# A change to a kernel

A Trainium2 kernel in Tile for eight cores. Each change is traced through the code before it is run; then its result is given, and at the end why.

## The inputs

From the reference program:

~~~python
kernel_name = 'mk_conv_preact_d1_conv_nchw256_336103'
~~~

The reference program's inputs, by name, type and shape, before any split over the cores:

~~~text
x: bfloat16 [32, 256, 56, 56]
L0_conv_qk_w: bfloat16 [512, 256]
L0_conv_v_w: bfloat16 [256, 256]
~~~

## The kernel

This version passes the check below.

~~~python
import concourse.bass as bass
from concourse import mybir
from concourse.libnrt import PhysicalAddress, get_dma_mask_from_physical
from concourse.masks import make_identity
from concourse.replica_groups import logical_to_physical_core_id
BF = mybir.dt.bfloat16
F32 = mybir.dt.float32
AF = mybir.ActivationFunctionType
OP = mybir.AluOpType
POOL = mybir.EngineType.Pool
NIMG = 4
HW = 3136
EPS = 1e-5
SCALE = 64 ** (-0.5)
def input_shard_spec():
    return {}
class Main:
    def __init__(self, tc, ins, outs):
        self.tc, self.nc = tc, tc.nc
        self.x, self.wqk, self.wv = ins["x"], ins["L0_conv_qk_w"], ins["L0_conv_v_w"]
        self.out = outs[0]
    def pools(self, es):
        tc = self.tc
        e = es.enter_context
        self.cst = e(tc.sbuf_pool(name="cst", bufs=1))
        self.xp = e(tc.sbuf_pool(name="xp", bufs=2))
        self.up = e(tc.sbuf_pool(name="up", bufs=2))
        self.vp = e(tc.sbuf_pool(name="vp", bufs=3))
        self.np_ = e(tc.sbuf_pool(name="natp", bufs=4))
        self.pp = e(tc.sbuf_pool(name="pp", bufs=9))
        self.sp = e(tc.sbuf_pool(name="sp", bufs=2))
        self.ps_s = e(tc.psum_pool(name="ps_s", bufs=1))
        self.ps_ro = e(tc.psum_pool(name="ps_ro", bufs=2))
        self.ps_pv = e(tc.psum_pool(name="ps_pv", bufs=2))
        self.dram = e(tc.tile_pool(name="dram", bufs=1, space=bass.MemoryType.DRAM))
    def consts(self):
        nc, cst = self.nc, self.cst
        self.ident = cst.tile([128, 128], BF, name="ident")
        make_identity(nc, self.ident[:])
        self.G = cst.tile([128, 128], F32, name="G")
        nc.vector.memset(self.G[:], 0.125)
        g3 = self.G[:].rearrange("p (g e) -> p g e", e=8)
        nc.gpsimd.affine_select(
            out=g3, in_=g3, compare_op=OP.is_ge, fill=0.0, base=0,
            pattern=[[-8, 16], [0, 8]], channel_multiplier=1,
        )
        nc.gpsimd.affine_select(
            out=g3, in_=g3, compare_op=OP.is_ge, fill=0.0, base=7,
            pattern=[[8, 16], [0, 8]], channel_multiplier=-1,
        )
        self.nhalf = cst.tile([128, 2], F32, name="nhalf")
        nc.vector.memset(self.nhalf[:], -0.5)
        self.Z = cst.tile([128, 80], BF, name="Z")
        nc.vector.memset(self.Z[:], 0.0)
        nc.vector.memset(self.Z[:, 15:16], 1.0)
        self.Z0 = cst.tile([128, 64], BF, name="Z0")
        nc.vector.memset(self.Z0[:], 0.0)
        nc.vector.memset(self.Z0[:, 0:1], 1.0)
        nc.vector.memset(self.Z0[:, 16:64], 1.0)
        self.B = cst.tile([128, 16, 64], BF, name="B")
        nc.vector.tensor_tensor(
            out=self.B[:],
            in0=self.ident[:, 0:16].unsqueeze(2).to_broadcast([128, 16, 64]),
            in1=self.ident[:, 64:80].unsqueeze(2).to_broadcast([128, 16, 64]),
            op=OP.add,
        )
    def weights(self):
        nc, cst = self.nc, self.cst
        raw = cst.tile([128, 6, 256], BF, name="wraw")
        nc.scalar.dma_start(out=raw[:, 0:4, :], in_=self.wqk.rearrange("(b p) c -> p b c", p=128))
        nc.scalar.dma_start(out=raw[:, 4:6, :], in_=self.wv.rearrange("(b p) c -> p b c", p=128))
        self.WT = cst.tile([128, 2, 768], BF, name="WT")
        for ct in range(2):
            for b in range(6):
                ps = self.ps_pv.tile([128, 1024], BF, name="pv")
                nc.tensor.transpose(ps[:, 0:128], raw[:, b, ct * 128:(ct + 1) * 128], self.ident[:])
                nc.scalar.copy(self.WT[:, ct, b * 128:(b + 1) * 128], ps[:, 0:128])
    def load(self, n):
        nc = self.nc
        xt = self.xp.tile([128, 2, HW], BF, name="xt")
        src = self.x[bass.ds(self.pid * NIMG + n, 1)].rearrange("o (t p) h w -> p (o t) (h w)", p=128)
        for ct in range(2):
            nc.sync.dma_start(out=xt[:, ct, :], in_=src[:, ct, :])
        return xt
    def norm_steps(self, xt, img):
        nc, sp = self.nc, self.sp
        bn = sp.tile([128, 2, 7, 6], F32, name="bn")
        mv = sp.tile([128, 2, 2], F32, name="mv")
        def stat(ct, a):
            nc.vector.bn_stats(bn[:, ct, a, :], xt[:, ct, a * 448:(a + 1) * 448])
        def finish():
            for ct in range(2):
                nc.vector.bn_aggr(mv[:, ct, :], bn[:, ct].rearrange("p a s -> p (a s)"))
            sq = sp.tile([128, 2, 1], F32, name="sq")
            nc.vector.tensor_tensor(out=sq[:], in0=mv[:, :, 0:1], in1=mv[:, :, 0:1], op=OP.mult)
            nc.vector.tensor_tensor(out=mv[:, :, 1:2], in0=mv[:, :, 1:2], in1=sq[:], op=OP.add)
            gp = self.ps_pv.tile([128, 512], F32, name="pv")
            nc.tensor.matmul(gp[:, 0:4], self.G[:], mv[:].rearrange("p a s -> p (a s)"), start=True, stop=True)
            gm = sp.tile([128, 2, 2], F32, name="gm")
            nc.vector.tensor_copy(gm[:].rearrange("p a s -> p (a s)"), gp[:, 0:4])
            var = sp.tile([128, 2, 1], F32, name="var")
            nc.vector.tensor_tensor(out=var[:], in0=gm[:, :, 0:1], in1=gm[:, :, 0:1], op=OP.mult)
            nc.vector.scalar_tensor_tensor(
                out=var[:], in0=gm[:, :, 1:2], scalar=EPS, in1=var[:], op0=OP.add, op1=OP.subtract
            )
            rs = sp.tile([128, 2, 1], F32, name="rs")
            nc.gpsimd.tensor_tensor(out=rs[:], in0=var[:], in1=self.nhalf[:].unsqueeze(2), op=OP.pow)
            nb = sp.tile([128, 2, 1], F32, name="nb")
            nc.vector.scalar_tensor_tensor(
                out=nb[:], in0=gm[:, :, 0:1], scalar=-1.0, in1=rs[:], op0=OP.mult, op1=OP.mult
            )
            img["xn"] = xn = self.xp.tile([128, 2, HW], BF, name="xn")
            for ct in range(2):
                nc.vector.tensor_scalar(
                    out=xn[:, ct, :], in0=xt[:, ct, :], scalar1=rs[:, ct, :], scalar2=nb[:, ct, :],
                    op0=OP.mult, op1=OP.add,
                )
        return [lambda ct=ct, a=a: stat(ct, a) for ct in range(2) for a in range(7)] + [finish]
    def proj_steps(self, u, img, order):
        nc, up = self.nc, self.up
        t = u["t"]
        for nm in ("q", "kr", "kc"):
            u[nm] = up.tile([128, HW], BF, name=nm)
        for nm in ("vr", "vc"):
            u[nm] = up.tile([128, HW + 16], BF, name=nm)
            nc.gpsimd.memset(u[nm][:, HW:HW + 16], 0.0)
        def step(which, a):
            ob = {"q": t, "k": 2 + t, "v": 4 + t}[which]
            ps = self.ps_pv.tile([128, 512], F32, name="pv")
            for ct in range(2):
                nc.tensor.matmul(
                    ps[:, 0:448], self.WT[:, ct, ob * 128:(ob + 1) * 128],
                    img["xn"][:, ct, a * 448:(a + 1) * 448], start=(ct == 0), stop=(ct == 1),
                )
            rem = lambda z: z[:, 0:HW].rearrange("p (i j a b) -> p a i j b", i=8, j=8, a=7)[:, a]
            def close(z, s):
                z5 = z[:, 0:HW].rearrange("p (i j a b) -> p i a j b", i=8, j=8, a=7)
                s4 = s.rearrange("p (r j b) -> p r j b", r=8, j=8)
                return (
                    (z5[:, a, a:7], s4[:, 0:7 - a]),
                    (z5[:, a + 1, 0:a + 1], s4[:, 7 - a:8]),
                )
            if which == "k":
                nc.scalar.activation(rem(u["kr"]), ps[:, 0:448].rearrange("p (i b j) -> p i j b", i=8, b=7), AF.Copy)
                for d, s in close(u["kc"], ps[:, 0:448]):
                    nc.scalar.activation(d, s, AF.Copy)
                return
            if which == "q":
                nc.scalar.activation(u["q"][:, a * 448:(a + 1) * 448], ps[:, 0:448], AF.Copy)
                return
            nat = self.np_.tile([128, 448], BF, name="nat")
            dst = nat[:]
            nc.scalar.activation(dst, ps[:, 0:448], AF.Relu)
            nc.gpsimd.tensor_copy(rem(u["vr"]), dst.rearrange("p (i b j) -> p i j b", i=8, b=7))
            for d, s in close(u["vc"], dst):
                nc.gpsimd.tensor_copy(d, s)
        return [lambda w=w, a=a: step(w, a) for w, a in order]
    def windows(self, u, kind, w):
        r, j = w
        o = (r * 8 + j) * 49
        x = "rc"[kind]
        k, v = u["k" + x][:, o:o + 49], u["v" + x][:, o:o + 64]
        if kind == 0:
            q = u["q"][:].rearrange("p (a i b j) -> p i j a b", a=7, i=8, b=7)[:, r, j]
        else:
            q = u["q"][:].rearrange("p (i a j b) -> p i j a b", i=8, a=7, j=8)[:, r, j]
        return q, k, v
    def vt_step(self, u, kind, b):
        nc = self.nc
        vt = self.vp.tile([128, 2, 8, 64], BF, name="vt")
        for h in range(2):
            ps = self.ps_pv.tile([128, 1024], BF, name="pv")
            for j in range(8):
                for c in range(2):
                    v = self.windows(u, kind, (2 * b + c, j))[2]
                    nc.tensor.transpose(
                        ps[64 * c:64 * c + 64, j * 64:(j + 1) * 64], v[64 * h:64 * h + 64],
                        self.ident[64 * h:64 * h + 64, 64 * h:64 * h + 64],
                    )
            dst = vt[:, h].rearrange("p j d -> p (j d)")
            if h == 0:
                nc.vector.tensor_copy(dst, ps[:, 0:512])
            else:
                nc.scalar.activation(dst, ps[:, 0:512], AF.Copy)
        u["vt", kind, b] = vt
    def s_step(self, u, kind, b):
        nc = self.nc
        S = self.S
        for j in range(8):
            for h in range(2):
                for c in range(2):
                    q, k, _ = self.windows(u, kind, (2 * b + c, j))
                    nc.tensor.matmul(
                        S[64 * c:64 * c + 49, h, j * 49:(j + 1) * 49], k[64 * h:64 * h + 64],
                        q[64 * h:64 * h + 64], start=True, stop=True, skip_group_check=True,
                    )
        P = self.pp.tile([128, 2, 392], BF, name="P")
        nc.scalar.activation(P[0:113], S[0:113, :, 0:392], AF.Exp, scale=SCALE)
        u["P", kind, b] = P
    def den_step(self, u, kind):
        nc = self.nc
        D = self.ps_ro.tile([128, 2, 512], F32, name="ro")
        for b in range(4):
            P = u["P", kind, b]
            for qt in range(4):
                i = qt * 4 + b
                for r in range(2):
                    for h in range(2):
                        first = b == 0 and qt == 0
                        sel = self.Z0[64 * r:64 * r + 49, :] if first else self.Z[64 * r:64 * r + 49, 15 - i:79 - i]
                        nc.tensor.matmul(
                            D[64 * h:64 * h + 64, r, 0:98], sel, P[64 * r:64 * r + 49, h, qt * 98:(qt + 1) * 98],
                            start=first, stop=(b == 3 and qt == 3),
                        )
        rec = self.sp.tile([128, 2, 98], BF, name="rec")
        nc.vector.reciprocal(rec[:], D[:, :, 0:98])
        u["rec", kind] = rec
    def rb_step(self, u, kind, b):
        nc = self.nc
        rec, P = u["rec", kind], u["P", kind, b]
        rb = self.ps_ro.tile([128, 2, 512], F32, name="ro")
        for qt in range(4):
            i = qt * 4 + b
            for h in range(2):
                for c in range(2):
                    nc.tensor.matmul(
                        rb[64 * c:64 * c + 64, h, qt * 98:(qt + 1) * 98], self.B[64 * h:64 * h + 64, i, :],
                        rec[64 * h:64 * h + 64, c, :], start=True, stop=True, skip_group_check=True,
                    )
        nc.vector.tensor_tensor(out=P[0:113], in0=P[0:113], in1=rb[0:113, :, 0:392], op=OP.mult)
    def av_step(self, u, kind, b):
        nc = self.nc
        P, vt = u["P", kind, b], u["vt", kind, b]
        o = self.ps_ro.tile([128, 2, 512], F32, name="ro")
        for j in range(8):
            for c in range(2):
                for h in range(2):
                    oc = o[64 * h:64 * h + 64, c, 0:392]
                    if kind == 0:
                        oc = oc.rearrange("p (a b j) -> p j a b", a=7, b=7)[:, j]
                    else:
                        oc = oc.rearrange("p (a j b) -> p j a b", a=7, j=8)[:, j]
                    nc.tensor.matmul(
                        oc, vt[64 * c:64 * c + 49, h, j, :], P[64 * c:64 * c + 49, h, j * 49:(j + 1) * 49],
                        start=True, stop=True, skip_group_check=True,
                    )
        first = kind == u["kinds"][0]
        src = u["xt"][:, u["t"], :] if first else u["tr"][:]
        dst = u["tr"][:] if first else u["to"][:]
        if kind == 0:
            v = "p (a i w) -> p i a w"
            src, dst = (z.rearrange(v, a=7, i=8)[:, 2 * b:2 * b + 2] for z in (src, dst))
            o3 = o[:, :, 0:392].rearrange("p c (a w) -> p c a w", a=7)
        else:
            src, dst = (z[:, 784 * b:784 * b + 784].rearrange("p (c f) -> p c f", c=2) for z in (src, dst))
            o3 = o[:, :, 0:392]
        nc.vector.tensor_tensor(out=dst, in0=o3, in1=src, op=OP.add)
    def send(self, u):
        nc, tc = self.nc, self.tc
        n, t = u["n"], u["t"]
        to = u["to"]
        land = self.land
        cc, sem = self.cc, self.cc.sems[n * 2 + t]
        for arm in tc.SwitchCoreId([POOL], n=128):
            r = arm.logical % 8
            l0 = arm.logical - r
            p0 = logical_to_physical_core_id(l0)
            pa = PhysicalAddress.from_phys(p0)
            if r == 0:
                if n == 0 and t == 0:
                    cc.wait_entry_barrier(synchronizes=[land[0, 0][:]])
                tot = sum(
                    bin(get_dma_mask_from_physical(logical_to_physical_core_id(l0 + s), p0)).count("1")
                    for s in range(1, 8)
                )
                cc.wait_inc(sem, tot, acquire=[land[n, t][:]])
            else:
                cc.remote_dma(
                    land[n, t][r - 1], to[:], remote_sem=sem, pid=pa.pnc, routing_id=pa.rid,
                    dma_engine_mask=get_dma_mask_from_physical(arm.pa.phys, p0),
                )
        with tc.If(self.pid == 0):
            src = land[n, t]
            nc.sync.dma_start(
                out=self.out[n, t * 128:(t + 1) * 128].rearrange("p h w -> p (h w)"), in_=to[:]
            )
            for s in range(1, 8):
                nc.sync.dma_start(
                    out=self.out[s * NIMG + n, t * 128:(t + 1) * 128].rearrange("p h w -> p (h w)"), in_=src[s - 1]
                )
    def run(self):
        from contextlib import ExitStack
        nc, tc = self.nc, self.tc
        with ExitStack() as es:
            es.enter_context(nc.allow_low_precision(reason="bf16 reciprocals of fp32 sums"))
            self.pools(es)
            self.pid = nc.sync.partition_id()
            self.S = self.ps_s.tile([128, 2, 512], F32, name="S")
            nc.vector.memset(self.S[:], 0.0)
            self.consts()
            self.land = {}
            for n in range(NIMG):
                for t in range(2):
                    self.land[n, t] = self.dram.tile([7, 128, HW], BF, name=f"land{n}{t}", addr_space="Local")
            self.cc = es.enter_context(tc.collective(
                replica_groups=[list(range(8))], shared_outs=[z[:] for z in self.land.values()], sems=8
            ))
            with tc.manual_schedule(engines={
                mybir.EngineType.PE, mybir.EngineType.Activation, mybir.EngineType.DVE, POOL
            }):
                self.body()
    def body(self):
        imgs = [{} for _ in range(NIMG)]
        imgs[0]["xt"] = self.load(0)
        self.weights()
        for s in self.norm_steps(imgs[0]["xt"], imgs[0]):
            s()
        units = [dict(n=n, t=t, kinds=(0, 1)) for n in range(NIMG) for t in range(2)]
        units[0]["kinds"] = (1, 0)
        by_chunk = [(w, a) for a in range(7) for w in ("k", "q", "v")]
        by_kind = [(w, a) for w in ("k", "q", "v") for a in range(7)]
        todo = self.proj_steps(units[0], imgs[0], by_chunk)
        for s in todo[0:6]:
            s()
        todo = todo[6:]
        stats = []
        batches = [(u, k, b) for u in units for k in u["kinds"] for b in range(4)]
        N = len(batches)
        for g in range(N + 7):
            if g < N:
                u, k, b = batches[g]
                it, ui = g % 8, g // 8
                n, t = u["n"], u["t"]
                if it == 0:
                    u["xt"] = imgs[n]["xt"]
                    u["tr"] = self.up.tile([128, HW], BF, name="tr")
                    u["to"] = self.up.tile([128, HW], BF, name="to")
                    if t == 0 and n + 1 < NIMG:
                        imgs[n + 1]["xt"] = self.load(n + 1)
                        stats = self.norm_steps(imgs[n + 1]["xt"], imgs[n + 1])
                    if ui > 0 and ui + 1 < len(units):
                        todo = self.proj_steps(units[ui + 1], imgs[units[ui + 1]["n"]], by_kind)
                if ui == 0 and it == 3:
                    todo = self.proj_steps(units[1], imgs[0], by_kind)
                self.s_step(u, k, b)
                cnt = (6, 6, 3, 4, 4, 4, 4, 5)[it] if ui == 0 else (3, 3, 3, 3, 3, 2, 2, 2)[it]
                for s in todo[0:cnt]:
                    s()
                todo = todo[cnt:]
            if g % 4 == 0 and g > 0 and g <= N:
                u, k, _ = batches[g - 1]
                self.den_step(u, k)
            if 0 <= g - 5 < N:
                self.rb_step(*batches[g - 5])
            if 0 <= g - 6 < N:
                u, k, b = batches[g - 6]
                self.av_step(u, k, b)
                if (g - 6) % 8 == 7:
                    self.send(u)
            if 0 <= g - 5 < N:
                self.vt_step(*batches[g - 5])
            if g < N and t == 0 and it >= 2:
                m = 3 if it < 7 else 1
                for s in stats[0:m]:
                    s()
                stats = stats[m:]
def kernel(tc, ins, outs):
    Main(tc, ins, outs).run()
~~~

## The check

Each version is built for the chip and then run in the instruction-level simulator with its race detector on. The run must end, and the outputs must be finite and agree with the reference within bounds. A version can fail by a data race, a semaphore race, a deadlock, NaN or inf, wrong values, a read of memory that it has not written, or a refusal by the build. The simulator fills memory that was never written with NaN and refuses most reads of bytes that still belong to an earlier tile. Tile gives a tile its slot at its first write; tiles of one tag take their slots in the order in which the code first writes them, while other ready work may be reordered; a deadlock over slots is found when the kernel is built.

## Change 1, to the kernel above

~~~diff
--- before.py
+++ after.py
@@ -82,18 +82,21 @@
         for ct in range(2):
             nc.sync.dma_start(out=xt[:, ct, :], in_=src[:, ct, :])
         return xt
-    def norm_steps(self, xt, img):
+    def norm_steps(self, xt, img, split=False):
         nc, sp = self.nc, self.sp
         bn = sp.tile([128, 2, 7, 6], F32, name="bn")
         mv = sp.tile([128, 2, 2], F32, name="mv")
         def stat(ct, a):
             nc.vector.bn_stats(bn[:, ct, a, :], xt[:, ct, a * 448:(a + 1) * 448])
         def finish():
-            for ct in range(2):
+            nbn = 1 if split else 2
+            for ct in range(nbn):
                 nc.vector.bn_aggr(mv[:, ct, :], bn[:, ct].rearrange("p a s -> p (a s)"))
             sq = sp.tile([128, 2, 1], F32, name="sq")
-            nc.vector.tensor_tensor(out=sq[:], in0=mv[:, :, 0:1], in1=mv[:, :, 0:1], op=OP.mult)
-            nc.vector.tensor_tensor(out=mv[:, :, 1:2], in0=mv[:, :, 1:2], in1=sq[:], op=OP.add)
+            nc.vector.tensor_tensor(out=sq[:, 0:nbn], in0=mv[:, 0:nbn, 0:1], in1=mv[:, 0:nbn, 0:1], op=OP.mult)
+            nc.vector.tensor_tensor(out=mv[:, 0:nbn, 1:2], in0=mv[:, 0:nbn, 1:2], in1=sq[:, 0:nbn], op=OP.add)
+            if split:
+                nc.vector.tensor_scalar(out=mv[:, 1, :], in0=sums[:], scalar1=1.0 / HW, scalar2=None, op0=OP.mult)
             gp = self.ps_pv.tile([128, 512], F32, name="pv")
             nc.tensor.matmul(gp[:, 0:4], self.G[:], mv[:].rearrange("p a s -> p (a s)"), start=True, stop=True)
             gm = sp.tile([128, 2, 2], F32, name="gm")
@@ -115,16 +118,22 @@
                     out=xn[:, ct, :], in0=xt[:, ct, :], scalar1=rs[:, ct, :], scalar2=nb[:, ct, :],
                     op0=OP.mult, op1=OP.add,
                 )
-        return [lambda ct=ct, a=a: stat(ct, a) for ct in range(2) for a in range(7)] + [finish]
+        if split:
+            sums = sp.tile([128, 2], F32, name="sums")
+            junk = self.xp.tile([128, 2, HW], BF, name="xn")
+            nc.scalar.activation(junk[:, 0, :], xt[:, 1, :], AF.Copy, accum_out=sums[:, 0:1])
+            nc.scalar.activation(junk[:, 1, :], xt[:, 1, :], AF.Square, accum_out=sums[:, 1:2])
+        return [lambda ct=ct, a=a: stat(ct, a) for ct in range(1 if split else 2) for a in range(7)] + [finish]
     def proj_steps(self, u, img, order):
         nc, up = self.nc, self.up
         t = u["t"]
         for nm in ("q", "kr", "kc"):
             u[nm] = up.tile([128, HW], BF, name=nm)
-        for nm in ("vr", "vc"):
-            u[nm] = up.tile([128, HW + 16], BF, name=nm)
-            nc.gpsimd.memset(u[nm][:, HW:HW + 16], 0.0)
         def step(which, a):
+            if which == "v" and a == 0:
+                for nm in ("vr", "vc"):
+                    u[nm] = up.tile([128, HW + 16], BF, name=nm)
+                    nc.gpsimd.memset(u[nm][:, HW:HW + 16], 0.0)
             ob = {"q": t, "k": 2 + t, "v": 4 + t}[which]
             ps = self.ps_pv.tile([128, 512], F32, name="pv")
             for ct in range(2):
@@ -140,7 +149,7 @@
                     (z5[:, a, a:7], s4[:, 0:7 - a]),
                     (z5[:, a + 1, 0:a + 1], s4[:, 7 - a:8]),
                 )
-            if which == "k":
+            if which == "k" and a in (3, 6):
                 nc.scalar.activation(rem(u["kr"]), ps[:, 0:448].rearrange("p (i b j) -> p i j b", i=8, b=7), AF.Copy)
                 for d, s in close(u["kc"], ps[:, 0:448]):
                     nc.scalar.activation(d, s, AF.Copy)
@@ -150,9 +159,9 @@
                 return
             nat = self.np_.tile([128, 448], BF, name="nat")
             dst = nat[:]
-            nc.scalar.activation(dst, ps[:, 0:448], AF.Relu)
-            nc.gpsimd.tensor_copy(rem(u["vr"]), dst.rearrange("p (i b j) -> p i j b", i=8, b=7))
-            for d, s in close(u["vc"], dst):
+            nc.scalar.activation(dst, ps[:, 0:448], AF.Relu if which == "v" else AF.Copy)
+            nc.gpsimd.tensor_copy(rem(u[which + "r"]), dst.rearrange("p (i b j) -> p i j b", i=8, b=7))
+            for d, s in close(u[which + "c"], dst):
                 nc.gpsimd.tensor_copy(d, s)
         return [lambda w=w, a=a: step(w, a) for w, a in order]
     def windows(self, u, kind, w):
@@ -167,22 +176,19 @@
         return q, k, v
     def vt_step(self, u, kind, b):
         nc = self.nc
-        vt = self.vp.tile([128, 2, 8, 64], BF, name="vt")
+        u["vt", kind, b] = vt = self.vp.tile([128, 2, 8, 64], BF, name="vt")
+        ps = self.ps_ro.tile([128, 2, 1024], BF, name="ro")
         for h in range(2):
-            ps = self.ps_pv.tile([128, 1024], BF, name="pv")
             for j in range(8):
                 for c in range(2):
                     v = self.windows(u, kind, (2 * b + c, j))[2]
                     nc.tensor.transpose(
-                        ps[64 * c:64 * c + 64, j * 64:(j + 1) * 64], v[64 * h:64 * h + 64],
+                        ps[64 * c:64 * c + 64, h, j * 64:(j + 1) * 64], v[64 * h:64 * h + 64],
                         self.ident[64 * h:64 * h + 64, 64 * h:64 * h + 64],
                     )
-            dst = vt[:, h].rearrange("p j d -> p (j d)")
-            if h == 0:
-                nc.vector.tensor_copy(dst, ps[:, 0:512])
-            else:
-                nc.scalar.activation(dst, ps[:, 0:512], AF.Copy)
-        u["vt", kind, b] = vt
+        f = "p j d -> p (j d)"
+        nc.vector.tensor_copy(vt[:, 0].rearrange(f), ps[:, 0, 0:512])
+        return lambda: nc.scalar.activation(vt[:, 1].rearrange(f), ps[:, 1, 0:512], AF.Copy)
     def s_step(self, u, kind, b):
         nc = self.nc
         S = self.S
@@ -212,8 +218,10 @@
                             D[64 * h:64 * h + 64, r, 0:98], sel, P[64 * r:64 * r + 49, h, qt * 98:(qt + 1) * 98],
                             start=first, stop=(b == 3 and qt == 3),
                         )
+        ln = self.sp.tile([128, 2, 98], F32, name="ln")
+        nc.scalar.activation(ln[:], D[:, :, 0:98], AF.Ln)
         rec = self.sp.tile([128, 2, 98], BF, name="rec")
-        nc.vector.reciprocal(rec[:], D[:, :, 0:98])
+        nc.scalar.activation(rec[:], ln[:], AF.Exp, scale=-1.0)
         u["rec", kind] = rec
     def rb_step(self, u, kind, b):
         nc = self.nc
@@ -297,6 +305,7 @@
             self.pid = nc.sync.partition_id()
             self.S = self.ps_s.tile([128, 2, 512], F32, name="S")
             nc.vector.memset(self.S[:], 0.0)
+            nc.scalar.preload_act_table_set("natural_log_exp_and_others")
             self.consts()
             self.land = {}
             for n in range(NIMG):
@@ -313,7 +322,7 @@
         imgs = [{} for _ in range(NIMG)]
         imgs[0]["xt"] = self.load(0)
         self.weights()
-        for s in self.norm_steps(imgs[0]["xt"], imgs[0]):
+        for s in self.norm_steps(imgs[0]["xt"], imgs[0], True):
             s()
         units = [dict(n=n, t=t, kinds=(0, 1)) for n in range(NIMG) for t in range(2)]
         units[0]["kinds"] = (1, 0)
@@ -344,21 +353,24 @@
                     todo = self.proj_steps(units[1], imgs[0], by_kind)
                 self.s_step(u, k, b)
                 cnt = (6, 6, 3, 4, 4, 4, 4, 5)[it] if ui == 0 else (3, 3, 3, 3, 3, 2, 2, 2)[it]
-                for s in todo[0:cnt]:
-                    s()
-                todo = todo[cnt:]
-            if g % 4 == 0 and g > 0 and g <= N:
-                u, k, _ = batches[g - 1]
-                self.den_step(u, k)
+            if g % 4 == 0 and 0 < g <= N:
+                self.den_step(*batches[g - 1][0:2])
+            rest = self.vt_step(*batches[g - 5]) if 0 <= g - 5 < N else None
+            steps = todo[0:cnt] if g < N else []
+            todo = todo[cnt:]
+            for s in steps[0:1]:
+                s()
+            if rest:
+                rest()
+            for s in steps[1:]:
+                s()
             if 0 <= g - 5 < N:
                 self.rb_step(*batches[g - 5])
             if 0 <= g - 6 < N:
-                u, k, b = batches[g - 6]
-                self.av_step(u, k, b)
+                u6, k6, b6 = batches[g - 6]
+                self.av_step(u6, k6, b6)
                 if (g - 6) % 8 == 7:
-                    self.send(u)
-            if 0 <= g - 5 < N:
-                self.vt_step(*batches[g - 5])
+                    self.send(u6)
             if g < N and t == 0 and it >= 2:
                 m = 3 if it < 7 else 1
                 for s in stats[0:m]:
~~~

### Trace

1. Hunks in order.
   - `norm_steps` gains `split`: `bn_aggr`, `sq` and the `mv` update cover ct 0 only, and ct 1 of `mv` comes from `sums`. New tag "sums" in `sp`; `junk` takes tag "xn" in `xp`.
   - `proj_steps`: "vr"/"vc" and their memsets move into the (v,0) step.
   - K chunks other than 3 and 6 go through `nat` and Pool.
   - `vt_step`: one "ro" PSUM tile instead of two "pv" tiles; the ACT half is returned as a lambda.
   - `den_step`: Ln then Exp(-1) on ACT, new tag "ln".
   - `run`: a table preload.
   - `body`: `split` for image 0; order s, den, vt, first step, `rest`, other steps, rb, av, send.

2. Does `split` give right statistics? `sums` is assigned in `norm_steps` after `finish` is defined, but `finish` runs later, so the closure resolves. `sums[:, 0:1]` holds the sum of x for ct 1, `sums[:, 1:2]` the sum of x². `mv[:, 1, :]` is [128,2], as is `sums[:]`; times 1/3136 it is (mean, E[x²]). For ct 0 the old var + mean² gives the same pair. All four columns of `mv` are written before the matmul reads `gp[:, 0:4]`'s operand. The accumulator adds fp32 results, per the Trainium skill's page on ScalarE activation tables, so the bf16 `junk` output does not round the sums. For other images `split` is False and `nbn` is 2, the old code.

3. Does `junk` exhaust tag "xn"? Two slots: `junk` takes one, xn0 the other, xn1 reuses junk's, whose accessors are only the two ACT writes at the start. xn2 takes xn0's slot. xn2 is first written in `finish` in unit 2 (it 6, g=22); xn0's last reader is unit 1's projection, ended at g=7. No wait points forward.

4. Is V written before it is read under the lazy names? Unit 0: by_chunk puts (v,0) at index 2, inside the six prelude steps; 6+6+6+3=21 finishes at g=2. First `vt_step` is at g=5. Unit 1: counts 4,4,4,4,5 from g=3 end at g=7; its first vt is g=13. Unit 2: 3,3,3,3,3,2,2,2 from g=8 to g=15; first vt g=21. The window read reaches 3087+64=3151, inside 3152, with the tail memset. Closed.

5. Can the new vr take a slot whose old tile is still read later in the code? Unit 2's (v,0) is index 14, the third step at it 4, g=12. It takes unit 0's slot. Unit 0's last vt is batch 7 at 7+5=12, and `rest = self.vt_step(...)` is written before `for s in steps`. The reader thus precedes the memset in code; Pool waits on PE transposes that depend on earlier work only. For a middle unit ui, the (v,0) of ui+1 is at 8ui+4 and the last vt of ui-1 is at 8(ui-1)+12=8ui+4: the same tight fit, in the right order. Only the new placement of vt ahead of the steps makes this hold.

6. K on Pool: `which + "r"` yields "kr"/"kc" for k, "vr"/"vc" for v; q returns earlier. Func is Copy for k, Relu for v. Pool touches only SBUF `nat`, never PSUM. First trips for unit 0, kind 1: batch 0 needs window rows 0,1, hence chunks 0,1, the six prelude steps. g=1 needs chunks to 3 (12 steps done), g=2 to 5 (18), g=3 to 6 (21). Later units complete K before their first s_step. kc slots: unit 2's first K step at g=8 follows unit 0's last s_step at g=7. `nat` has four slots, each released by earlier Pool copies. Core 0's Pool stall in `wait_inc` now delays K too, but the senders on other cores do not wait for anything in core 0's later K; no cycle among the printed lines.

7. "ro" slots. [128,2,1024] BF is 4096 bytes, as [128,2,512] F32; PSUM stays 4+8+4=16 KiB. At g=8 the sequence after rb7, o7 is D8, V8, rb8, o8. D8 takes rb7's slot (DVE multiply, earlier), V8 takes o7's (DVE add, earlier), rb8 takes D8's (the Ln), o8 takes V8's, freed by the DVE copy and `rest()`, both written before av. At g=9, without D, V9 takes rb8's, rb9 takes o8's, o9 takes V9's. At the end, g=68 has the last vt and rb, g=70 the last av. `rest` is always run when set, even with `steps` empty. No forward wait.

8. Bank conflict in the merged V tile? Half h occupies 2 KiB, one bank: DVE reads bank 0 and ACT bank 1. Inside a bank all transposes share row tile 64h and differ in column tile 64c, and the two row tiles write different banks, so the skill's warning about different row tiles sharing a bank is met. Outputs are 64 contiguous bf16 at even starts, so paired-slot writes land at their own addresses. All columns 0:512 on 128 partitions are written before evacuation.

9. `vp`: vt(g-5) is now written before av reads vt(g-6): two live of three. P: nine slots, seven live. rec: at g=8 the new one is written while rb of batch 3 still needs the old, two live of two; the next at g=12 follows that. Moving den before the steps reads only P of g-4 to g-1.

10. Ln of D: could a row be zero? Z0 has ones at 0 and 16:64, so unused rows get the first sum; rows 1 to 15 each get one i. All are sums of exponentials, hence positive. exp(-ln d)=1/d, rounded to bf16 as before. `ln` is fp32 and the Ln→Exp dependence goes through a tile.

11. Table set: `natural_log_exp_and_others` holds exp and ln; cheap functions are fillers in every set. Whether Square is listed the skill does not say, but loads are placed before activations that need one, so it costs time only. The body of `preload_act_table_set` is not printed; nothing is rested on it.

12. Variables: `u6,k6,b6` replace reassigned names; the stats guard uses `t` and `it`, not altered. `todo = todo[cnt:]` past N acts on an empty list. SBUF growth is about 1.6 KiB on roughly 175 KiB.

13. Weighing: no fault was followed to a failure. The riskiest new access is the (v,0) memset on a slot whose last transposes sit in the same trip; `rest = self.vt_step(...)` standing ahead of the step loop closes it. Residual risk lies in builder acceptance of the preload and of Copy with `accum_out`. The forecast is that the check will be passed.

Verdict before the run: it passes the check (chance of passing: 82 in 100).

### Result

The version passed the check.

## Why change 1 passed

A near version deadlocked:

~~~text
concourse.bass_interp.DeadlockException: Deadlock detected!
Tile xt_2551 (needed by I-2552, InstDMACopy from kernel.py::83) is waiting for a slot of tag 'xt' (without tag= or offset=, a tile's tag is its name) of pool 'xp' (bufs=2); all of that tag's slots are held by xt_164, xt_288.
Tile vr_1141 (needed by I-1142, InstMemset from kernel.py::134) is waiting for a slot of tag 'vr' (without tag= or offset=, a tile's tag is its name) of pool 'up' (bufs=2); all of that tag's slots are held by vr_242, vr_497.
[cut]
~~~

From that version to this one:

~~~diff
--- before.py
+++ after.py
@@ -130,8 +130,9 @@
         for nm in ("q", "kr", "kc"):
             u[nm] = up.tile([128, HW], BF, name=nm)
-        for nm in ("vr", "vc"):
-            u[nm] = up.tile([128, HW + 16], BF, name=nm)
-            nc.gpsimd.memset(u[nm][:, HW:HW + 16], 0.0)
         def step(which, a):
+            if which == "v" and a == 0:
+                for nm in ("vr", "vc"):
+                    u[nm] = up.tile([128, HW + 16], BF, name=nm)
+                    nc.gpsimd.memset(u[nm][:, HW:HW + 16], 0.0)
             ob = {"q": t, "k": 2 + t, "v": 4 + t}[which]
             ps = self.ps_pv.tile([128, 512], F32, name="pv")
~~~

Where it could most easily have broken is the Pool queue when unit 2 takes its `vr` slot. Tag "vr" has two slots. Unit 0's is freed by `vt_step` of batch 7, at g=12.

The near version issues the memset inside `proj_steps` itself, called at g=8. Its message fits: `vr_1141`, needed by `I-1142, InstMemset`, finds both slots held by `vr_242` and `vr_497`, the tiles of units 0 and 1. Pool follows code order under `manual_schedule`, so the K copies of unit 2 stand behind that memset. K chunks 0, 1, 2, 4 and 5 need `nat` tiles and only four slots exist. Likely the fifth, at g=9, stops ACT, so Exp and the transposes of g=12 never come; the `nat` wait is not in the printed text. The blocked `xt_2551` likely follows from that.

In this version `if which == "v" and a == 0:` puts the memset third at g=12, behind all K copies. That trip's `vt_step` is also written first, so the slot wait points backward.

The kernel before the change also issued the memset at g=8 and passed: K went through ACT alone, and V's first `nat` came at g=12. The rule comes from the code (queue order and slot counts); the message confirms the tag.

On a chip. No chip run of this version is shown, and a pass in the simulator leaves that open.

The trace in hindsight. The pass was reached partly by a wrong reason. Step 5 decided it: it found the slot and the g=12 reader, but missed that the memset had to go behind the K copies.
Step 5, "Only the new placement of vt ahead of the steps makes this hold": false as a condition for passing; the placement only sets the code order. The earlier kernel put the memset at g=8 and the vt at the end of g=12, and passed. Step 13 repeats this cause.
Step 6, "Core 0's Pool stall in `wait_inc`": false; by default that call executes nothing and holds no engine.
Step 7, "g=70 the last av": it is g=69, as g-6=63.
The pass settles the doubts over the preload and Copy with `accum_out` for build and simulator only. Step 11 left the preload's unseen body aside.

To carry over. When copies move onto an in-order queue, check whether a slot-waiting write such as a memset already stands ahead of them there, and count whether the copies' own buffers last until that slot is freed.
